# A change to a kernel

A Trainium2 kernel in raw Bass. Each change is traced through the code before it is run; then its result is given, and at the end why.

## The inputs

From the reference program:

~~~python
kernel_name = 'mk_flamingo_gated_d1_seqx_r4_7e94e8'
~~~

The reference program's inputs, by name, type and shape:

~~~text
x: float32 [4, 512, 512]
ctx_1024: float32 [4, 512, 256]
g_xattn: float32 [1]
g_ffn: float32 [1]
L0_xattn_Wq: float32 [128, 256]
L0_xattn_bq: float32 [128]
L0_xattn_Wk: float32 [128, 256]
L0_xattn_bk: float32 [128]
L0_ffn_gate_w: float32 [1408, 512]
L0_ffn_up_w: float32 [1408, 512]
L0_ffn_down_w: float32 [512, 1408]
L0_ffn_gate_s: float32 [1408]
L0_ffn_up_s: float32 [1408]
L0_ffn_down_s: float32 [512]
~~~

## The kernel

This version passes the check below.

~~~python
import concourse.bass as bass
from concourse import mybir
from concourse.alu_op_type import AluOpType as ALU
from contextlib import ExitStack
P = 128
B, S, C, D, F = 4, 512, 256, 128, 1408
T = S // P
CT = C // P
NU = F // P
NP = 3 * T
EPS = 1e-5
HI, LO = 0, 1
Q, K = 0, 1
GATE, UP, DOWN = 0, 1, 2
W3 = 3
WARM_UP = 18
DMA = 16
EVENTS = [("unit", 1), ("unit", 2), ("unit", 3), ("unit", 4), ("unit", 5), ("turn", (0, 1)),
          ("unit", 6), ("turn", (2,)), ("unit", 7), ("turn", (3,)), ("unit", 8), ("unit", 9), ("unit", 10),
          ("unit", NU)]
LAST_EVENTS = [e for e in EVENTS if e[0] == "unit" and e[1] < NU]
NE = len(EVENTS)
NTURN = sum(e[0] == "turn" for e in EVENTS)
STATS_AFTER, NORM_AFTER = 2, 4
def flamingo_kernel(nc, x, xT, ctxT, wqk, bqk, gates, w3, scales, down_s, out):
    f32, f32r, i32 = mybir.dt.float32, mybir.dt.float32r, mybir.dt.int32
    ACT = mybir.ActivationFunctionType
    AX = mybir.AxisListType
    ds = bass.ds
    x_rows = x.rearrange("b (t p) n -> b p t n", p=P)
    out_rows = out.rearrange("b (t p) n -> b p t n", p=P)
    xT_rows = xT.rearrange("b (k p) l -> b p k l", p=P)
    ctxT_rows = ctxT.rearrange("b (c p) s -> b p c s", p=P)
    with ExitStack() as stack:
        def sb(name, shape, dt=f32):
            return stack.enter_context(nc.sbuf_tensor(name, shape, dt))
        def sem(name):
            return stack.enter_context(nc.semaphore(name))
        X = sb("X", [P, B * T, S])
        Whi = sb("Whi", [P, W3, T * F], f32r)
        wraw = sb("wraw", [P, W3, F])
        actT = sb("actT", [P, 2, 2, T, S], f32r)
        mixT = sb("mixT", [P, 2, T, S], f32r)
        work = sb("work", [P, T, S])
        xraw = sb("xraw", [P, T, S])
        craw = sb("craw", [P, CT, S])
        csp = sb("csp", [P, 2, CT, S], f32r)
        qks = sb("qks", [P, 2, 2, S], f32r)
        wqs = sb("wqs", [P, 2, 2, CT, D], f32r)
        dsb = sb("dsb", [P, S])
        ident = sb("ident", [P, P])
        ones = sb("ones", [P, 1])
        half = sb("half", [P, T])
        zero = sb("zero", [P, 1])
        start = sb("start", [P, 2])
        epst = sb("epst", [P, T])
        bias = sb("bias", [P, 2])
        g2 = sb("g2", [P, 2])
        tg = sb("tg", [P, 2])
        usc = sb("usc", [P, 2, NU])
        st = sb("st", [P, T, 6])
        mv = sb("mv", [P, T, 2])
        ve = sb("ve", [P, T])
        rs = sb("rs", [P, T])
        ms = sb("ms", [P, T])
        s1 = sb("s1", [P, B * T])
        nb = sb("nb", [P, B * T])
        nmax = sb("nmax", [P, T])
        rsum = sb("rsum", [P, T])
        rinv = sb("rinv", [P, T])
        odd = sb("odd", [P, NP])
        oddp = sb("oddp", [P, 1])
        flag = sb("flag", [1, 1], i32)
        wqraw = work[:, 0, :]
        hid = work[:, 2:4, :]
        scaled = [work[:, 0, :], work[:, 1, :], wraw[:, 0, F - S:F], wraw[:, 1, F - S:F]]
        Whi_flat = Whi[:, :, :].rearrange("p m f -> p (m f)")
        wlo_gu = csp[:, :, :, :].rearrange("p a c s -> p (a c s)")
        wlo_dn = qks[:, :, :, :].rearrange("p a c s -> p (a c s)")
        actf = actT[:, :, :, :, :].rearrange("p e a k s -> p (e a k s)")
        Xf = X[:, :, :].rearrange("p t n -> p (t n)")
        def fl(ap):
            return ap.bitcast(f32)
        sc = stack.enter_context(nc.psum_tensor("sc", [P, T, S], f32))
        slot = stack.enter_context(nc.psum_tensor("slot", [P, 2, 2, S], f32))
        ctx_in, wqk_in, small_in, xt_in, x_in, const_in = (sem(n) for n in (
            "ctx_in", "wqk_in", "small_in", "xt_in", "x_in", "const_in"))
        w_in = [sem(f"w_in{n}") for n in range(W3)]
        ident_set, ident_ready = sem("ident_set"), sem("ident_ready")
        wqk_hi, wqk_lo, ctx_hi, ctx_lo = sem("wqk_hi"), sem("wqk_lo"), sem("ctx_hi"), sem("ctx_lo")
        proj_done, qk_hi, qk_lo = sem("proj_done"), sem("qk_hi"), sem("qk_lo")
        score_done, max_ready, exp_done, inv_ready, attn_ready = (sem(n) for n in (
            "score_done", "max_ready", "exp_done", "inv_ready", "attn_ready"))
        turned, turned_hi, turned_lo = sem("turned"), sem("turned_hi"), sem("turned_lo")
        xt_hi, xt_lo = sem("xt_hi"), sem("xt_lo")
        stats_raw, stats_ready, pool_step, scale_ready, tanh_ready = (sem(n) for n in (
            "stats_raw", "stats_ready", "pool_step", "scale_ready", "tanh_ready"))
        xt_scaled, const_set = sem("xt_scaled"), sem("const_set")
        shifted, mix_done, mix_free = sem("shifted"), sem("mix_done"), sem("mix_free")
        w_hi, w_checked, odd_summed, odd_total, flag_ready, dsb_ready = (sem(n) for n in (
            "w_hi", "w_checked", "odd_summed", "odd_total", "flag_ready", "dsb_ready"))
        stats2_raw, stats2_ready, rstd2_ready, normed = (sem(n) for n in (
            "stats2_raw", "stats2_ready", "rstd2_ready", "normed"))
        slot_ready, slot_free, silu_done, hid_hi, hid_lo, down_done = (sem(n) for n in (
            "slot_ready", "slot_free", "silu_done", "hid_hi", "hid_lo", "down_done"))
        out_free, bank_done, y_ready, y_last, y_out = (sem(n) for n in ("out_free", "bank_done", "y_ready", "y_last", "y_out"))
        raw_in, wlo_gu_ready, wlo_dn_ready = sem("raw_in"), sem("wlo_gu_ready"), sem("wlo_dn_ready")
        block = stack.enter_context(nc.Block())
        def by_weights(eng, program):
            eng.wait_ge(flag_ready, 1)
            some = eng.value_load(flag[0:1, 0:1], min_val=0, max_val=1)
            with eng.If(some > 0):
                program(True)
            with eng.Else():
                program(False)
        def events(b, last):
            for j, (kind, what) in enumerate(LAST_EVENTS if last else EVENTS):
                yield kind, what, b * NE + 1 + j, (1 + j) % 2
        @block.sync
        def _(sp):
            def load_piece(j, n):
                sp.dma_start(wraw[:, n, :], w3[ds(W3 * j + n, 1)].rearrange("o p f -> (o p) f")).then_inc(w_in[n], DMA)
            sp.dma_start(wqraw.rearrange("p (m c d) -> p m c d", m=2, c=CT),
                         wqk.rearrange("m (c p) d -> p m c d", p=P)).then_inc(wqk_in, DMA)
            sp.dma_start(craw[:, :, :], ctxT_rows[0]).then_inc(ctx_in, DMA)
            sp.dma_start(bias[:, :], bqk).then_inc(small_in, DMA)
            sp.dma_start(g2[:, :], gates.partition_broadcast(P)).then_inc(small_in, DMA)
            def load_context(b):
                sp.wait_ge(ctx_lo, b)
                sp.dma_start(craw[:, :, :], ctxT_rows[ds(b, 1)].rearrange("o p c s -> (o p) c s")).then_inc(ctx_in, DMA)
            def load_x(b):
                sp.wait_ge(x_in, b * DMA)
                sp.dma_start(Xf[:, ds(b * (T * S), T * S)].rearrange("p (t n) -> p t n", n=S),
                             x_rows[ds(b, 1)].rearrange("o p t n -> (o p) t n")).then_inc(x_in, DMA)
            def loads(b, more):
                if more:
                    load_context(b + 2)
                sp.wait_ge(xt_lo, (b + 1) * T)
                sp.dma_start(xraw[:, :, :], xT_rows[ds(b + 1, 1)].rearrange("o p k l -> (o p) k l")).then_inc(xt_in, DMA)
                for n in range(W3):
                    sp.wait_ge(w_checked, b * W3 + n + 1)
                    load_piece(b + 1, n)
                    if n == 0 and more:
                        load_x(b + 2)
            sp.dma_start(xraw[:, :, :], xT_rows[0]).then_inc(xt_in, DMA)
            load_context(1)
            sp.dma_start(X[:, 0:T, :], x_rows[0]).then_inc(x_in, DMA)
            load_piece(0, 0)
            sp.dma_start(usc[:, :, :].rearrange("p a u -> p (a u)"), scales).then_inc(const_in, DMA)
            sp.dma_start(dsb[:, :], down_s.partition_broadcast(P)).then_inc(const_in, DMA)
            load_piece(0, 1)
            load_piece(0, 2)
            load_x(1)
            with sp.Fori(0, B - 2) as b:
                loads(b, True)
            loads(B - 2, False)
            def phase_b(general):
                def raw_weights(b, i):
                    u, c = b * NU + i, (i % NU) * P
                    if not isinstance(b, int) or u > 0:
                        sp.wait_ge(wlo_dn_ready, u)
                    for m in (GATE, UP):
                        sp.dma_start(wraw[:, m, 0:T * P].rearrange("p (k c) -> p k c", c=P),
                                     w3[m * T:(m + 1) * T, :, c:c + P].rearrange("k p c -> p k c")).then_inc(raw_in, DMA)
                    for q in range(T):
                        at = (i % NU) * S + q * P
                        sp.dma_start(wraw[:, DOWN, q * P:(q + 1) * P],
                                     w3[DOWN * T + at // F, :, at % F:at % F + P]).then_inc(raw_in, DMA)
                def batch(b, last):
                    if general:
                        for kind, i, _, _ in events(b, last):
                            if kind == "unit":
                                raw_weights(b, i)
                    if not last:
                        sp.wait_ge(y_ready, (b + 1) * T)
                        sp.dma_start(out_rows[ds(b, 1)].rearrange("o p t n -> (o p) t n"),
                                     Xf[:, ds(b * (T * S), T * S)].rearrange("p (t n) -> p t n", n=S)).then_inc(y_out, DMA)
                    else:
                        for t, done, count in ((0, y_ready, b * T + 1), (1, y_last, 1), (2, y_ready, b * T + 2), (3, y_last, 2)):
                            sp.wait_ge(done, count)
                            sp.dma_start(out_rows[b][:, t, :], X[:, b * T + t, :]).then_inc(y_out, DMA)
                if general:
                    raw_weights(0, 0)
                with sp.Fori(0, B - 1) as b:
                    batch(b, False)
                batch(B - 1, True)
                sp.wait_ge(y_out, (B - 1 + T) * DMA)
            by_weights(sp, phase_b)
        @block.tensor
        def _(pe):
            MM = nc.tensor.matmul
            def project(b):
                pe.wait_ge(ctx_hi, b + 1)
                for m in (Q, K):
                    steps = [(wp, cp, c) for wp, cp in ((HI, HI), (LO, HI), (HI, LO)) for c in range(CT)]
                    for n, (wp, cp, c) in enumerate(steps):
                        if m == Q and n == 2 * CT:
                            pe.wait_ge(ctx_lo, b + 1)
                        last = MM(slot[:, 0, m, :], wqs[:, wp, m, c, :], csp[:, cp, c, :],
                                  start=(n == 0), stop=(n == len(steps) - 1))
                    last.then_inc(proj_done, 1)
            def scores(b):
                pe.wait_ge(qk_lo, 2 * b + 2)
                for t in range(T):
                    for n, (qp, kp) in enumerate(((HI, HI), (LO, HI), (HI, LO))):
                        last = MM(sc[:, t, :], qks[:, qp, Q, t * P:(t + 1) * P], qks[:, kp, K, :],
                                  start=(n == 0), stop=(n == 2))
                    last.then_inc(score_done, 1)
            def turn(bank, src, k):
                for t in range(T):
                    last = nc.tensor.transpose(bank[:, t * P:(t + 1) * P], src[:, t, k * P:(k + 1) * P], ident[:, :])
                return last
            def turn_attention(b):
                pe.wait_ge(attn_ready, (b + 1) * T)
                for k in range(T):
                    last = turn(sc[:, k, :], work, k)
                    if k % 2:
                        last.then_inc(turned, 1)
            def mix(b, t):
                pe.wait_ge(mix_free, b * T + t + 1)
                pe.wait_ge(xt_lo, b * T + t + 1)
                steps = ([(k, xp, HI) for k in range(T) for xp in (HI, LO)] + [(k, HI, LO) for k in range(T)])
                for n, (k, xp, ap) in enumerate(steps):
                    if t == 0 and k % 2 == 0 and xp == HI:
                        pe.wait_ge((turned_hi, turned_lo)[ap], 2 * b + k // 2 + 1)
                    last = MM(slot[:, 1, t % 2, :], actT[:, 0, xp, k, t * P:(t + 1) * P], mixT[:, ap, k, :],
                              start=(n == 0), stop=(n == len(steps) - 1))
                last.then_inc(mix_done, 1)
            pe.wait_ge(ident_ready, 2)
            for n in range(WARM_UP):
                MM(sc[:, 0, 0:P], ident[:, :], ident[:, :], start=True, stop=True)
            pe.wait_ge(wqk_lo, 1)
            project(0)
            scores(0)
            with pe.Fori(0, B - 1) as b:
                turn_attention(b)
                project(b + 1)
                mix(b, 0)
                scores(b + 1)
                for t in range(1, T):
                    mix(b, t)
            turn_attention(B - 1)
            mix(B - 1, 0)
            mix(B - 1, 1)
            pe.wait_ge(normed, T)
            for k in range(T):
                last = turn(sc[:, k, :], xraw, k)
                if k % 2:
                    last.then_inc(turned, 1)
            mix(B - 1, 2)
            mix(B - 1, 3)
            pe.wait_ge(odd_summed, 1)
            MM(slot[0:1, 0, 0, 0:1], oddp[:, 0:1], ones[:, 0:1], start=True, stop=True).then_inc(odd_total, 1)
            def phase_b(general):
                parts = ((HI, HI), (HI, LO), (LO, HI))[:3 if general else 2]
                def gate_up(b, i, s):
                    c, buf = (i % NU) * P, (b + 1 + i // NU) % 2
                    if general:
                        pe.wait_ge(wlo_gu_ready, b * NU + i + 1)
                    for m in (GATE, UP):
                        steps = [(k, wp, ap) for k in range(T) for wp, ap in parts]
                        for n, (k, wp, ap) in enumerate(steps):
                            w = Whi[:, m, k * F + c:k * F + c + P] if wp == HI else wlo_gu[:, (m * T + k) * P:(m * T + k + 1) * P]
                            last = MM(slot[:, s, m, :], w, actf[:, ds(buf * (2 * T * S) + (ap * T + k) * S, S)],
                                      start=(n == 0), stop=(n == len(steps) - 1))
                    last.then_inc(slot_ready, 1)
                def down(b, i, high_first):
                    by_tile = [(t, n) for t in range(T) for n in range(len(parts))]
                    pe.wait_ge(hid_hi if high_first else hid_lo, b * NU + i + 1)
                    if general:
                        pe.wait_ge(wlo_dn_ready, b * NU + i + 1)
                    for step, (t, n) in enumerate(sorted(by_tile, key=lambda tn: tn[1] > 0) if high_first else by_tile):
                        if i == 0 and n == 0:
                            pe.wait_ge(out_free, b * T + t + 1)
                        if high_first and step == T:
                            pe.wait_ge(hid_lo, b * NU + i + 1)
                        wp, hp = parts[n]
                        w = Whi[:, DOWN, i * S:(i + 1) * S] if wp == HI else wlo_dn[:, 0:S]
                        last = MM(sc[:, t, :], mixT[:, hp, i % T, t * P:(t + 1) * P], w,
                                  start=(i == 0 and n == 0), stop=(i == NU - 1 and n == len(parts) - 1))
                        if i == NU - 1 and n == len(parts) - 1:
                            last.then_inc(bank_done, 1)
                    if i < NU - 1:
                        last.then_inc(down_done, 1)
                def batch(b, last):
                    late = last and not general
                    for kind, what, e, s in events(b, last):
                        pe.wait_ge(slot_free, e + 1)
                        if kind == "unit":
                            gate_up(b, what, s)
                            if not (late and what == NU - 2):
                                for i in range(what - (2 if late and what == NU - 1 else 1), what):
                                    down(b, i, False)
                        else:
                            for n, k in enumerate(what):
                                if k == 0:
                                    pe.wait_ge(normed, (b + 2) * T)
                                turned_now = turn(slot[:, s, n, :], xraw, k)
                            turned_now.then_inc(slot_ready, 1)
                    if last:
                        down(b, NU - 1, True)
                pe.wait_ge(out_free, T)
                gate_up(0, 0, 0)
                pe.wait_ge(mix_free, B * T + 2)
                with pe.Fori(0, B - 1) as b:
                    batch(b, False)
                batch(B - 1, True)
            by_weights(pe, phase_b)
        @block.scalar
        def _(act):
            A = nc.scalar.activation
            def context_hi(b):
                act.wait_ge(ctx_in, (b + 1) * DMA)
                if not isinstance(b, int) or b > 0:
                    act.wait_ge(proj_done, 2 * b)
                A(csp[:, HI, :, :], craw[:, :, :], ACT.Copy).then_inc(ctx_hi, 1)
            def project_hi(b, which):
                for m in which:
                    act.wait_ge(proj_done, 2 * b + m + 1)
                    A(qks[:, HI, m, :], slot[:, 0, m, :], ACT.Identity, bias=bias[:, m:m + 1]).then_inc(qk_hi, 1)
            def exp(b):
                for t in range(T):
                    act.wait_ge(max_ready, b * T + t + 1)
                    A(work[:, t, :], sc[:, t, :], ACT.Exp, bias=nmax[:, t:t + 1],
                      accum_out=rsum[:, t:t + 1]).then_inc(exp_done, 1)
            def softmax(b):
                exp(b)
                for t in range(T):
                    act.wait_ge(inv_ready, 2 * b + t // 2 + 1)
                    A(work[:, t, :], work[:, t, :], ACT.Copy, scale=rinv[:, t:t + 1]).then_inc(attn_ready, 1)
            def turned_hi_half(b, h, dst):
                act.wait_ge(turned, 2 * b + h + 1)
                A(dst[:, 2 * h:2 * h + 2, :], sc[:, 2 * h:2 * h + 2, :], ACT.Copy).then_inc(turned_hi, 1)
            def shift(b, tiles):
                act.wait_ge(scale_ready, b + 1)
                for t in tiles:
                    row = Xf[:, ds(b * (T * S) + t * S, S)]
                    A(row, row, ACT.Identity, bias=nb[:, ds(b * T + t, 1)]).then_inc(shifted, 1)
            def weights_hi(j, n):
                act.wait_ge(w_in[n], (j + 1) * DMA)
                A(Whi_flat[:, ds((j * W3 + n) * F, F)], wraw[:, n, :], ACT.Copy).then_inc(w_hi, 1)
            act.wait_ge(wqk_in, DMA)
            A(wqs[:, HI, :, :, :].rearrange("p m c d -> p (m c d)"), wqraw, ACT.Copy).then_inc(wqk_hi, 1)
            context_hi(0)
            act.wait_ge(small_in, 2 * DMA)
            A(tg[:, :], g2[:, :], ACT.Tanh).then_inc(tanh_ready, 1)
            project_hi(0, (Q, K))
            context_hi(1)
            exp(0)
            weights_hi(0, 0)
            def attend(b, more, more2):
                for h in range(2):
                    turned_hi_half(b, h, mixT[:, HI])
                shift(b, (0,))
                if more:
                    project_hi(b + 1, (Q,))
                shift(b, (1,))
                if more:
                    project_hi(b + 1, (K,))
                if more2:
                    context_hi(b + 2)
                weights_hi(b, 1)
                shift(b, (2, 3))
                if more:
                    softmax(b + 1)
                weights_hi(b, 2)
                if more:
                    weights_hi(b + 1, 0)
            with act.Fori(0, B - 2) as b:
                attend(b, True, True)
            attend(B - 2, True, False)
            attend(B - 1, False, False)
            for h in range(2):
                turned_hi_half(B, h, actT[:, 1, HI])
            def phase_b(general):
                def unit(b, i, e, s):
                    act.wait_ge(slot_ready, e + 1)
                    A(craw[:, s, :], slot[:, s, GATE, :], ACT.Silu, scale=usc[:, GATE, i % NU:i % NU + 1]).then_inc(silu_done, 1)
                    act.wait_ge(slot_free, e + 3)
                    A(mixT[:, HI, (i % NU) % T, :], hid[:, s, :], ACT.Copy).then_inc(hid_hi, 1)
                def batch(b, last):
                    for kind, what, e, s in events(b, last):
                        if kind == "unit":
                            unit(b, what, e, s)
                        else:
                            act.wait_ge(slot_ready, e + 1)
                            A(actf[:, ds((b % 2) * (2 * T * S) + (HI * T + what[0]) * S, len(what) * S)],
                              slot[:, s, 0:len(what), :].rearrange("p k s -> p (k s)"), ACT.Copy).then_inc(turned_hi, 1)
                unit(0, 0, 0, 0)
                with act.Fori(0, B - 1) as b:
                    batch(b, False)
                batch(B - 1, True)
            by_weights(act, phase_b)
        @block.vector
        def _(dve):
            V = nc.vector
            def project_lo(b):
                for m in (Q, K):
                    dve.wait_ge(qk_hi, 2 * b + m + 1)
                    V.scalar_tensor_tensor(out=qks[:, LO, m, :], in0=slot[:, 0, m, :], scalar=bias[:, m:m + 1],
                                           in1=fl(qks[:, HI, m, :]), op0=ALU.add, op1=ALU.subtract).then_inc(qk_lo, 1)
            def row_stats(b, tiles, raw):
                for t in tiles:
                    V.bn_stats(st[:, t, :], Xf[:, ds(b * (T * S) + t * S, S)]).then_inc(raw, 1)
            def mean_variance(ready):
                for t in range(T):
                    last = V.bn_aggr(mv[:, t, :], st[:, t, :])
                last.then_inc(ready, 1)
            def softmax_max(b, n):
                for t in range(0, T, n):
                    dve.wait_ge(score_done, b * T + t + n)
                    V.tensor_reduce(nmax[:, t:t + n], sc[:, t:t + n, :], AX.X, ALU.max, negate=True).then_inc(max_ready, n)
            def inverse_sums(b, h):
                dve.wait_ge(exp_done, b * T + 2 * h + 2)
                V.reciprocal(rinv[:, 2 * h:2 * h + 2], rsum[:, 2 * h:2 * h + 2]).then_inc(inv_ready, 1)
            def turned_lo_half(b, h, dst, done, n):
                dve.wait_ge(turned_hi, 2 * b + h + 1)
                V.tensor_tensor(dst[:, LO, 2 * h:2 * h + 2, :], sc[:, 2 * h:2 * h + 2, :],
                                fl(dst[:, HI, 2 * h:2 * h + 2, :]), ALU.subtract).then_inc(done, n)
            def x1(b, t):
                dve.wait_ge(mix_done, b * T + t + 1)
                dve.wait_ge(shifted, b * T + t + 1)
                row = Xf[:, ds(b * (T * S) + t * S, S)]
                V.scalar_tensor_tensor(out=row, in0=slot[:, 1, t % 2, :], scalar=s1[:, ds(b * T + t, 1)],
                                       in1=row, op0=ALU.mult, op1=ALU.add).then_inc(mix_free, 1)
            def weights_check(j, n):
                dve.wait_ge(w_hi, j * W3 + n + 1)
                V.scalar_tensor_tensor(out=wraw[:, n, :], in0=wraw[:, n, :], scalar=1.0,
                                       in1=fl(Whi_flat[:, ds((j * W3 + n) * F, F)]), op0=ALU.mult, op1=ALU.not_equal,
                                       accum_out=odd[:, ds(j * W3 + n, 1)]).then_inc(w_checked, 1)
            def norm(b):
                dve.wait_ge(rstd2_ready, b + 1)
                for t in range(T):
                    V.tensor_scalar(xraw[:, t, :], Xf[:, ds(b * (T * S) + t * S, S)], mv[:, t, 0:1], rs[:, t:t + 1],
                                    ALU.subtract, ALU.mult).then_inc(normed, 1)
            dve.wait_ge(wqk_hi, 1)
            V.tensor_tensor(wqs[:, LO, :, :, :].rearrange("p m c d -> p (m c d)"), wqraw,
                            fl(wqs[:, HI, :, :, :].rearrange("p m c d -> p (m c d)")), ALU.subtract).then_inc(wqk_lo, 1)
            dve.wait_ge(ctx_hi, 1)
            V.tensor_tensor(csp[:, LO, :, :], craw[:, :, :], fl(csp[:, HI, :, :]), ALU.subtract).then_inc(ctx_lo, 1)
            project_lo(0)
            softmax_max(0, 1)
            for h in range(2):
                inverse_sums(0, h)
                dve.wait_ge(inv_ready, h + 1)
                for t in (2 * h, 2 * h + 1):
                    V.tensor_scalar(work[:, t, :], work[:, t, :], rinv[:, t:t + 1], None, ALU.mult).then_inc(attn_ready, 1)
            dve.wait_ge(x_in, DMA)
            row_stats(0, range(T), stats_raw)
            dve.wait_ge(stats_raw, T)
            mean_variance(stats_ready)
            weights_check(0, 0)
            def attend(b):
                for h in range(2):
                    turned_lo_half(b, h, mixT, turned_lo, 1)
                project_lo(b + 1)
                dve.wait_ge(x_in, (b + 2) * DMA)
                dve.wait_ge(scale_ready, b + 1)
                row_stats(b + 1, (0,), stats_raw)
                x1(b, 0)
                row_stats(b + 1, (1,), stats_raw)
                softmax_max(b + 1, 2)
                row_stats(b + 1, (2,), stats_raw)
                inverse_sums(b + 1, 0)
                row_stats(b + 1, (3,), stats_raw)
                inverse_sums(b + 1, 1)
                dve.wait_ge(stats_raw, (b + 2) * T)
                x1(b, 1)
                mean_variance(stats_ready)
                weights_check(b, 1)
                x1(b, 2)
                weights_check(b, 2)
                x1(b, 3)
            with dve.Fori(0, B - 2) as b:
                attend(b)
                weights_check(b + 1, 0)
            attend(B - 2)
            for h in range(2):
                turned_lo_half(B - 1, h, mixT, turned_lo, 1)
            weights_check(B - 1, 0)
            dve.wait_ge(scale_ready, B)
            row_stats(0, range(T), stats2_raw)
            dve.wait_ge(stats2_raw, T)
            mean_variance(stats2_ready)
            x1(B - 1, 0)
            dve.wait_ge(xt_lo, B * T)
            norm(0)
            x1(B - 1, 1)
            weights_check(B - 1, 1)
            for h in range(2):
                turned_lo_half(B, h, actT[:, 1], out_free, 2)
            weights_check(B - 1, 2)
            dve.wait_ge(w_checked, NP)
            V.reduce_sum(oddp[:, :], odd[:, :], AX.X).then_inc(odd_summed, 1)
            x1(B - 1, 2)
            x1(B - 1, 3)
            dve.wait_ge(odd_total, 1)
            V.tensor_scalar(flag[:, :], slot[0:1, 0, 0, 0:1], 0.0, None, ALU.is_gt).then_inc(flag_ready, 1)
            dve.wait_ge(const_in, 2 * DMA)
            V.tensor_scalar(dsb[:, :], dsb[:, :], tg[:, 1:2], None, ALU.mult).then_inc(dsb_ready, 1)
            def phase_b(general):
                def unit(b, i, e, s):
                    if not (isinstance(b, int) and b == 0 and i == 0):
                        dve.wait_ge(hid_lo, b * NU + i)
                    dve.wait_ge(silu_done, b * NU + i + 1)
                    V.scalar_tensor_tensor(out=hid[:, s, :], in0=slot[:, s, UP, :], scalar=usc[:, UP, i % NU:i % NU + 1],
                                           in1=craw[:, s, :], op0=ALU.mult, op1=ALU.mult).then_inc(slot_free, 1)
                    dve.wait_ge(hid_hi, b * NU + i + 1)
                    V.tensor_tensor(mixT[:, LO, (i % NU) % T, :], hid[:, s, :], fl(mixT[:, HI, (i % NU) % T, :]),
                                    ALU.subtract).then_inc(hid_lo, 1)
                def batch(b, last):
                    turns = 0
                    for kind, what, e, s in events(b, last):
                        if kind == "unit":
                            if what == STATS_AFTER + 1 and not last:
                                dve.wait_ge(stats2_raw, (b + 2) * T)
                            unit(b, what, e, s)
                            if what == STATS_AFTER and not last:
                                row_stats(b + 1, range(T), stats2_raw)
                            if what == STATS_AFTER + 1 and not last:
                                mean_variance(stats2_ready)
                            if what == NORM_AFTER and not last:
                                norm(b + 1)
                        else:
                            turns += 1
                            dve.wait_ge(turned_hi, 2 * (B + 1) + b * NTURN + turns)
                            at, n = (b % 2) * (2 * T * S), len(what) * S
                            V.tensor_tensor(actf[:, ds(at + (LO * T + what[0]) * S, n)],
                                            slot[:, s, 0:len(what), :].rearrange("p k s -> p (k s)"),
                                            fl(actf[:, ds(at + (HI * T + what[0]) * S, n)]), ALU.subtract).then_inc(slot_free, 1)
                    if not last:
                        for t in range(T):
                            dve.wait_ge(bank_done, b * T + t + 1)
                            V.tensor_tensor(scaled[t], sc[:, t, :], dsb[:, :], ALU.mult).then_inc(out_free, 1)
                    else:
                        dve.wait_ge(y_ready, b * T)
                        for n, t in enumerate((0, 2, 1, 3)):
                            dve.wait_ge(bank_done, b * T + t + 1)
                            V.tensor_tensor(scaled[t], sc[:, t, :], dsb[:, :], ALU.mult).then_inc(out_free, 1)
                            if t % 2:
                                dve.wait_ge(out_free, (b + 1) * T + n + 1)
                                V.tensor_tensor(X[:, b * T + t, :], X[:, b * T + t, :], scaled[t], ALU.add).then_inc(y_last, 1)
                unit(0, 0, 0, 0)
                dve.wait_ge(dsb_ready, 1)
                with dve.Fori(0, B - 1) as b:
                    batch(b, False)
                batch(B - 1, True)
            by_weights(dve, phase_b)
        @block.gpsimd
        def _(pool):
            G = nc.gpsimd
            G.memset(half[:, :], -0.5)
            G.memset(zero[:, :], 0.0).then_inc(const_set, 1)
            G.memset(epst[:, :], EPS).then_inc(const_set, 1)
            G.memset(ones[:, :], 1.0).then_inc(ident_ready, 1)
            G.memset(start[:, 0:1], 0.0).then_inc(mix_free, 2)
            G.memset(start[:, 1:2], 0.0).then_inc(slot_free, 2)
            G.memset(ident[:, :], 1.0).then_inc(ident_set, 1)
            pool.wait_ge(ident_set, 1)
            G.affine_select(out=ident[:, :], in_=ident[:, :], compare_op=ALU.is_equal, fill=0.0, base=0,
                            pattern=[[-1, P]], channel_multiplier=1).then_inc(ident_ready, 1)
            def split_x(b, t):
                cols = slice(t * P, (t + 1) * P)
                G.tensor_tensor(actT[:, 0, HI, :, cols], xraw[:, :, cols],
                                zero[:, 0:1].unsqueeze(1).to_broadcast([P, T, P]), ALU.add).then_inc(xt_hi, 1)
                pool.wait_ge(xt_hi, b * T + t + 1)
                G.tensor_tensor(actT[:, 0, LO, :, cols], xraw[:, :, cols], fl(actT[:, 0, HI, :, cols]),
                                ALU.subtract).then_inc(xt_lo, 1)
            def context_lo(b):
                pool.wait_ge(ctx_hi, b + 1)
                G.tensor_tensor(csp[:, LO, :, :], craw[:, :, :], fl(csp[:, HI, :, :]), ALU.subtract).then_inc(ctx_lo, 1)
            def rstd(step):
                G.tensor_tensor(ve[:, :], mv[:, :, 1], epst[:, :], ALU.add).then_inc(pool_step, 1)
                pool.wait_ge(pool_step, step)
                return G.tensor_tensor(rs[:, :], ve[:, :], half[:, :], ALU.pow)
            def scale_x(b):
                pool.wait_ge(stats_ready, b + 1)
                rstd(2 * b + 1).then_inc(pool_step, 1)
                G.tensor_scalar(ms[:, :], mv[:, :, 0], -1.0, None, ALU.mult)
                pool.wait_ge(pool_step, 2 * b + 2)
                G.tensor_tensor(s1[:, ds(b * T, T)], rs[:, :], tg[:, 0:1].to_broadcast([P, T]), ALU.mult).then_inc(xt_scaled, 1)
                pool.wait_ge(xt_scaled, b + 1)
                G.tensor_tensor(nb[:, ds(b * T, T)], ms[:, :], s1[:, ds(b * T, T)], ALU.mult).then_inc(scale_ready, 1)
            pool.wait_ge(const_set, 2)
            pool.wait_ge(xt_in, DMA)
            split_x(0, 0)
            split_x(0, 1)
            context_lo(1)
            split_x(0, 2)
            split_x(0, 3)
            pool.wait_ge(tanh_ready, 1)
            scale_x(0)
            def attend(b, more2):
                pool.wait_ge(xt_in, (b + 2) * DMA)
                for t in range(T):
                    pool.wait_ge(mix_done, b * T + t + 1)
                    split_x(b + 1, t)
                    if t == 0:
                        if more2:
                            context_lo(b + 2)
                        scale_x(b + 1)
            with pool.Fori(0, B - 2) as b:
                attend(b, True)
            attend(B - 2, False)
            def rstd2(b):
                pool.wait_ge(stats2_ready, b + 1)
                rstd(2 * B + b + 1).then_inc(rstd2_ready, 1)
            rstd2(0)
            def phase_b(general):
                def low_weights(b, i):
                    u, c = b * NU + i, (i % NU) * P
                    pool.wait_ge(raw_in, (u + 1) * (2 + T) * DMA)
                    if not isinstance(b, int) or u > 0:
                        pool.wait_ge(silu_done, u)
                    for m in (GATE, UP):
                        last = G.tensor_tensor(wlo_gu[:, m * T * P:(m + 1) * T * P].rearrange("p (k c) -> p k c", c=P),
                                               wraw[:, m, 0:T * P].rearrange("p (k c) -> p k c", c=P),
                                               fl(Whi[:, m, :]).rearrange("p (k f) -> p k f", f=F)[:, :, c:c + P], ALU.subtract)
                    last.then_inc(wlo_gu_ready, 1)
                    if i == NU:
                        pool.wait_ge(bank_done, (b + 1) * T)
                    elif i > 0:
                        pool.wait_ge(down_done, b * (NU - 1) + i)
                    G.tensor_tensor(wlo_dn[:, 0:S], wraw[:, DOWN, 0:S], fl(Whi[:, DOWN, (i % NU) * S:(i % NU + 1) * S]),
                                    ALU.subtract).then_inc(wlo_dn_ready, 1)
                def batch(b, last):
                    for kind, what, e, s in events(b, last):
                        if kind == "unit":
                            if general:
                                low_weights(b, what)
                            if what == STATS_AFTER + 2 and not last:
                                rstd2(b + 1)
                    for n, t in enumerate((0, 2) if last else range(T)):
                        pool.wait_ge(out_free, (b + 1) * T + n + 1)
                        row = Xf[:, ds(b * (T * S) + t * S, S)]
                        G.tensor_tensor(row, row, scaled[t], ALU.add).then_inc(y_ready, 1)
                if general:
                    low_weights(0, 0)
                with pool.Fori(0, B - 1) as b:
                    batch(b, False)
                batch(B - 1, True)
            by_weights(pool, phase_b)
def kernel(**inputs):
    import numpy as np
    import concourse.bacc as bacc
    from concourse.bass_utils import run_bass_kernel_spmd
    a = {k: np.asarray(v) for k, v in inputs.items()}
    def rows(w, tiles):
        return w.reshape(tiles, P, -1).transpose(1, 0, 2).reshape(P, -1)
    arrays = {
        "x": a["x"],
        "xT": a["x"].transpose(0, 2, 1),
        "ctxT": a["ctx_1024"].transpose(0, 2, 1),
        "wqk": np.stack([a["L0_xattn_Wq"].T, a["L0_xattn_Wk"].T]),
        "bqk": np.stack([a["L0_xattn_bq"], a["L0_xattn_bk"]], axis=1),
        "gates": np.concatenate([a["g_xattn"], a["g_ffn"]]),
        "w3": np.concatenate([rows(a[f"L0_ffn_{w}_w"].T, n).reshape(P, T, F).transpose(1, 0, 2)
                              for w, n in (("gate", T), ("up", T), ("down", NU))]),
        "scales": np.concatenate([a["L0_ffn_gate_s"].reshape(NU, P).T, a["L0_ffn_up_s"].reshape(NU, P).T], axis=1),
        "down_s": a["L0_ffn_down_s"],
    }
    arrays = {k: np.ascontiguousarray(v) for k, v in arrays.items()}
    nc = bacc.Bacc("TRN2", target_bir_lowering=False, num_devices=1)
    args = [nc.dram_tensor(k, v.shape, mybir.dt.from_np(v.dtype), kind="ExternalInput").ap() for k, v in arrays.items()]
    out = nc.dram_tensor("out", (B, S, S), mybir.dt.float32, kind="ExternalOutput").ap()
    flamingo_kernel(nc, *args, out)
    return run_bass_kernel_spmd(nc, [arrays], core_ids=[0]).results[0]["out"]
~~~

## The check

Each version is built for the chip and then run in the instruction-level simulator with its race detector on. The run must end, and the outputs must be finite and agree with the reference within bounds. A version can fail by a data race, a semaphore race, a deadlock, NaN or inf, wrong values, a read of memory that it has not written, or a refusal by the build. The simulator fills memory that was never written with NaN and refuses most reads of bytes that still belong to an earlier tile. The race detector takes semaphore waits and drains, with what follows from them, as order. Queue order serves between TensorE's matmuls and transposes, except in the row-tile case below; on another engine it does not order a compute instruction's write after an earlier compute instruction's read, whatever the distance. It also counts as data races, when nothing orders them, two engines on one PSUM bank and 32-partition quadrant, reads included; two matmuls from different row tiles of one tiling mode into one bank and quadrant; and two Pool instructions in which different Q7 cores both read or both write the same 16 partitions, the cores being counted from each operand's start partition. A wait on an engine's compute instruction covers its earlier compute instructions. Most reads of SBUF or PSUM bytes last written under another tensor's name are refused, padding included.

## Change 1, to the kernel above

~~~diff
--- before.py
+++ after.py
@@ -96,7 +96,7 @@
         stats_raw, stats_ready, pool_step, scale_ready, tanh_ready = (sem(n) for n in (
             "stats_raw", "stats_ready", "pool_step", "scale_ready", "tanh_ready"))
         xt_scaled, const_set = sem("xt_scaled"), sem("const_set")
-        shifted, mix_done, mix_free = sem("shifted"), sem("mix_done"), sem("mix_free")
+        x1_added, mix_scaled, shifted, mix_done, mix_free = sem("x1_added"), sem("mix_scaled"), sem("shifted"), sem("mix_done"), sem("mix_free")
         w_hi, w_checked, odd_summed, odd_total, flag_ready, dsb_ready = (sem(n) for n in (
             "w_hi", "w_checked", "odd_summed", "odd_total", "flag_ready", "dsb_ready"))
         stats2_raw, stats2_ready, rstd2_ready, normed = (sem(n) for n in (
@@ -242,27 +242,34 @@
             turn_attention(B - 1)
             mix(B - 1, 0)
             mix(B - 1, 1)
+            mix(B - 1, 2)
+            mix(B - 1, 3)
             pe.wait_ge(normed, T)
             for k in range(T):
                 last = turn(sc[:, k, :], xraw, k)
                 if k % 2:
                     last.then_inc(turned, 1)
-            mix(B - 1, 2)
-            mix(B - 1, 3)
             pe.wait_ge(odd_summed, 1)
             MM(slot[0:1, 0, 0, 0:1], oddp[:, 0:1], ones[:, 0:1], start=True, stop=True).then_inc(odd_total, 1)
             def phase_b(general):
                 parts = ((HI, HI), (HI, LO), (LO, HI))[:3 if general else 2]
-                def gate_up(b, i, s):
+                def gate_up(b, i, s, first=False):
                     c, buf = (i % NU) * P, (b + 1 + i // NU) % 2
                     if general:
                         pe.wait_ge(wlo_gu_ready, b * NU + i + 1)
-                    for m in (GATE, UP):
-                        steps = [(k, wp, ap) for k in range(T) for wp, ap in parts]
-                        for n, (k, wp, ap) in enumerate(steps):
-                            w = Whi[:, m, k * F + c:k * F + c + P] if wp == HI else wlo_gu[:, (m * T + k) * P:(m * T + k + 1) * P]
-                            last = MM(slot[:, s, m, :], w, actf[:, ds(buf * (2 * T * S) + (ap * T + k) * S, S)],
-                                      start=(n == 0), stop=(n == len(steps) - 1))
+                    steps = [(m, k, n) for m in (GATE, UP) for k in range(T) for n in range(len(parts))]
+                    if first:
+                        steps.sort(key=lambda step: (step[2], step[1]))
+                    for m, k, n in steps:
+                        wp, ap = parts[n]
+                        if first and m == GATE and k % 2 == 0 and n < 2:
+                            if ap == HI:
+                                pe.wait_ge(turned_hi, 2 * B + k // 2 + 1)
+                            else:
+                                pe.wait_ge(out_free, k + 2)
+                        w = Whi[:, m, k * F + c:k * F + c + P] if wp == HI else wlo_gu[:, (m * T + k) * P:(m * T + k + 1) * P]
+                        last = MM(slot[:, s, m, :], w, actf[:, ds(buf * (2 * T * S) + (ap * T + k) * S, S)],
+                                  start=(k == 0 and n == 0), stop=(k == T - 1 and n == len(parts) - 1))
                     last.then_inc(slot_ready, 1)
                 def down(b, i, high_first):
                     by_tile = [(t, n) for t in range(T) for n in range(len(parts))]
@@ -299,9 +306,8 @@
                             turned_now.then_inc(slot_ready, 1)
                     if last:
                         down(b, NU - 1, True)
-                pe.wait_ge(out_free, T)
-                gate_up(0, 0, 0)
-                pe.wait_ge(mix_free, B * T + 2)
+                gate_up(0, 0, 0, first=True)
+                pe.wait_ge(mix_scaled, 2)
                 with pe.Fori(0, B - 1) as b:
                     batch(b, False)
                 batch(B - 1, True)
@@ -314,8 +320,8 @@
                 if not isinstance(b, int) or b > 0:
                     act.wait_ge(proj_done, 2 * b)
                 A(csp[:, HI, :, :], craw[:, :, :], ACT.Copy).then_inc(ctx_hi, 1)
-            def project_hi(b, which):
-                for m in which:
+            def project_hi(b):
+                for m in (Q, K):
                     act.wait_ge(proj_done, 2 * b + m + 1)
                     A(qks[:, HI, m, :], slot[:, 0, m, :], ACT.Identity, bias=bias[:, m:m + 1]).then_inc(qk_hi, 1)
             def exp(b):
@@ -344,24 +350,21 @@
             context_hi(0)
             act.wait_ge(small_in, 2 * DMA)
             A(tg[:, :], g2[:, :], ACT.Tanh).then_inc(tanh_ready, 1)
-            project_hi(0, (Q, K))
+            project_hi(0)
             context_hi(1)
             exp(0)
             weights_hi(0, 0)
             def attend(b, more, more2):
                 for h in range(2):
                     turned_hi_half(b, h, mixT[:, HI])
-                shift(b, (0,))
                 if more:
-                    project_hi(b + 1, (Q,))
-                shift(b, (1,))
-                if more:
-                    project_hi(b + 1, (K,))
+                    project_hi(b + 1)
+                shift(b, (0, 1))
                 if more2:
                     context_hi(b + 2)
                 weights_hi(b, 1)
-                shift(b, (2, 3))
                 if more:
+                    shift(b, (2, 3))
                     softmax(b + 1)
                 weights_hi(b, 2)
                 if more:
@@ -370,6 +373,12 @@
                 attend(b, True, True)
             attend(B - 2, True, False)
             attend(B - 1, False, False)
+            def scaled_mix(t):
+                act.wait_ge(mix_done, (B - 1) * T + t + 1)
+                A(work[:, t - 2, :], slot[:, 1, t % 2, :], ACT.Identity, bias=nb[:, (B - 1) * T + t:(B - 1) * T + t + 1],
+                  scale=s1[:, (B - 1) * T + t:(B - 1) * T + t + 1]).then_inc(mix_scaled, 1)
+            scaled_mix(2)
+            scaled_mix(3)
             for h in range(2):
                 turned_hi_half(B, h, actT[:, 1, HI])
             def phase_b(general):
@@ -449,11 +458,11 @@
             row_stats(0, range(T), stats_raw)
             dve.wait_ge(stats_raw, T)
             mean_variance(stats_ready)
-            weights_check(0, 0)
             def attend(b):
                 for h in range(2):
                     turned_lo_half(b, h, mixT, turned_lo, 1)
                 project_lo(b + 1)
+                weights_check(b, 0)
                 dve.wait_ge(x_in, (b + 2) * DMA)
                 dve.wait_ge(scale_ready, b + 1)
                 row_stats(b + 1, (0,), stats_raw)
@@ -471,31 +480,27 @@
                 x1(b, 2)
                 weights_check(b, 2)
                 x1(b, 3)
-            with dve.Fori(0, B - 2) as b:
+            with dve.Fori(0, B - 1) as b:
                 attend(b)
-                weights_check(b + 1, 0)
-            attend(B - 2)
             for h in range(2):
                 turned_lo_half(B - 1, h, mixT, turned_lo, 1)
             weights_check(B - 1, 0)
+            x1(B - 1, 0)
             dve.wait_ge(scale_ready, B)
             row_stats(0, range(T), stats2_raw)
             dve.wait_ge(stats2_raw, T)
             mean_variance(stats2_ready)
-            x1(B - 1, 0)
+            x1(B - 1, 1)
+            weights_check(B - 1, 1)
             dve.wait_ge(xt_lo, B * T)
             norm(0)
-            x1(B - 1, 1)
-            weights_check(B - 1, 1)
-            for h in range(2):
-                turned_lo_half(B, h, actT[:, 1], out_free, 2)
             weights_check(B - 1, 2)
             dve.wait_ge(w_checked, NP)
             V.reduce_sum(oddp[:, :], odd[:, :], AX.X).then_inc(odd_summed, 1)
-            x1(B - 1, 2)
-            x1(B - 1, 3)
+            turned_lo_half(B, 0, actT[:, 1], out_free, 2)
             dve.wait_ge(odd_total, 1)
             V.tensor_scalar(flag[:, :], slot[0:1, 0, 0, 0:1], 0.0, None, ALU.is_gt).then_inc(flag_ready, 1)
+            turned_lo_half(B, 1, actT[:, 1], out_free, 2)
             dve.wait_ge(const_in, 2 * DMA)
             V.tensor_scalar(dsb[:, :], dsb[:, :], tg[:, 1:2], None, ALU.mult).then_inc(dsb_ready, 1)
             def phase_b(general):
@@ -542,6 +547,7 @@
                                 V.tensor_tensor(X[:, b * T + t, :], X[:, b * T + t, :], scaled[t], ALU.add).then_inc(y_last, 1)
                 unit(0, 0, 0, 0)
                 dve.wait_ge(dsb_ready, 1)
+                dve.wait_ge(x1_added, 2)
                 with dve.Fori(0, B - 1) as b:
                     batch(b, False)
                 batch(B - 1, True)
@@ -606,6 +612,10 @@
                 pool.wait_ge(stats2_ready, b + 1)
                 rstd(2 * B + b + 1).then_inc(rstd2_ready, 1)
             rstd2(0)
+            for t in (2, 3):
+                pool.wait_ge(mix_scaled, t - 1)
+                row = X[:, (B - 1) * T + t, :]
+                G.tensor_tensor(row, row, work[:, t - 2, :], ALU.add).then_inc(x1_added, 1)
             def phase_b(general):
                 def low_weights(b, i):
                     u, c = b * NU + i, (i % NU) * P
~~~

### Trace

**Step 1. The hunks, in order.**
- Semaphores: two new names, `x1_added` and `mix_scaled`.
- PE: `mix(B - 1, 2)` and `mix(B - 1, 3)` move ahead of the `normed` wait and the four turns into `sc`.
- PE: `gate_up` gets `first`, a sorted step order and waits on `turned_hi` and `out_free` inside; start/stop are restated by `k` and `n`.
- PE: the waits `out_free, T` and `mix_free, B * T + 2` go, and `mix_scaled, 2` comes.
- ACT: `project_hi` does both halves before `shift(b, (0, 1))`; `shift(b, (2, 3))` runs only if `more`.
- ACT: `scaled_mix(2)` and `scaled_mix(3)` read `slot[:, 1, 0]` and `slot[:, 1, 1]`, and write `work[:, 0]` and `work[:, 1]`.
- DVE: `weights_check(b, 0)` moves into `attend`; the tail is reordered and `x1(B - 1, 2)`, `x1(B - 1, 3)` go; `x1_added, 2` is awaited before the phase B loop.
- Pool: after `rstd2(0)`, two adds into `X[:, 14]` and `X[:, 15]`.

**Step 2. Semaphore budget.** The list held 62 semaphores and becomes 64. The Trainium skill's overview gives 256 per NeuronCore, so space is not an issue.

**Step 3. mix_free and the moved mixes.** `mix(b, t)` waits `mix_free, b * T + t + 1`. Pool gives 2 at the start and each `x1` gives 1. Twelve come from batches 0 to 2, so 14 before batch 3; `x1(3,0)` makes 15 and `x1(3,1)` makes 16. `mix(3,2)` needs 15, `mix(3,3)` needs 16. Both are reachable without the removed `x1` calls. The only larger wait, 18, was deleted with them.

Can the PE now stall ahead of `normed`? `x1(3,1)` comes on DVE after `mean_variance(stats2_ready)` and before `norm(0)`, and needs `mix_done` 14 and `shifted` 14. Neither depends on `normed`. No cycle.

**Step 4. shifted.** In batches 0 to 2 ACT raises it four times each, to 12. In batch 3 `shift(b, (0, 1))` raises it to 13 and 14. `x1(3,0)` wants 13 and `x1(3,1)` wants 14. Nothing wants 15 or 16 any more.

`x1(3,0)` now precedes DVE's own `scale_ready, B` wait. Is `s1` for batch 3 ordered before it? `shift` begins with `act.wait_ge(scale_ready, b + 1)`, so `shifted` 13 carries `scale_ready` 4. Closed.

**Step 5. ACT order in attend.** `project_hi(b + 1)` waits `proj_done` 2b+3 and 2b+4. The PE gets there from `turn_attention(b)`, with `ctx_hi` b+2 and `ctx_lo` b+2 already supplied in the previous trip. Then `shift` waits `scale_ready` b+1, from Pool's previous trip. `context_hi(b + 2)` follows with `proj_done` 2(b+2), met. Pool's `context_lo(b + 2)` waits on that `ctx_hi`, and nothing ahead of it on ACT needs that `context_lo`. Trips 0, 1 and 2 all go through.

Banks: ACT reads `slot[:, 0, Q]` while the PE may write `slot[:, 0, K]`; each is 512 fp32, a whole bank, so they are distinct.

**Step 6. weights_check(b, 0) in attend.** It waits `w_hi` 3b+1. For b=0 ACT ran `weights_hi(0, 0)` before `attend`; for b=1 and 2 it runs at the end of ACT's preceding trip, after `load_piece(b, 0)`, which waits `w_checked` 3(b-1)+1.

Could the `x_in` wait just below it starve? Trip 1 wants 48. `load_x(2)` is issued in `loads(0)` after `w_checked` 1, which trip 0 produced. Trip 2 wants 64, from `load_x(3)` after `w_checked` 4, produced in trip 1. DVE issues checks in the order 0, 1, 2, so the count keeps its meaning. The last `weights_check(3, 0)` stands alone after the loop: 12 checks, matching `NP`.

**Step 7. DVE tail.** `row_stats(0, ...)` overwrites `st`, last read by the `bn_aggr` for batch 3. `dve.wait_ge(scale_ready, B)` implies `stats_ready` 4, so that read is over. The same wait covers Pool's reads of `mv` before `mean_variance` rewrites it. `norm(0)` writes `xraw`; `xt_lo, B * T` stands just before. It reads `mv` under `rstd2_ready`, which follows `stats2_ready`.

`turned_lo_half(B, 0)` waits `turned_hi` 9. ACT's part follows `scaled_mix(3)`, needing `mix_done` 16, which the PE reaches before `normed`. The PE's odd-sum matmul comes after the turns and needs `odd_summed`, raised earlier on DVE. `odd_total` therefore arrives. The second half waits `turned_hi` 10, independent of the flag.

**Step 8. scaled_mix.** The row used to become X + nb + s1·mix. Now `work` holds s1·mix + nb, and Pool adds it to an unshifted X. `shift` skips tiles 2 and 3 in batch 3, so nb enters once. The ScalarE page of the Trainium skill gives func(scale·in + bias) with [128,1] operands and PSUM reads, so the operands are legal.

Is `work[:, 0:2]` still being read? Its last reader is `turn_attention(3)`; ACT has waited `turned` 8 in `attend(3)`. `nb` and `s1` are ordered by ACT's own `scale_ready` 4. The reads wait `mix_done` 15 and 16; the PE's next write to `slot[:, 1]` comes after `mix_scaled, 2`.

**Step 9. Pool adds.** `mix_scaled` 1 and 2 gate `work[:, 0]` and `work[:, 1]`. X rows 14 and 15 were last read by `row_stats(3)`, which Pool passed through `stats_ready` 4. All operands are SBUF fp32 from partition 0, so cores keep their own partitions.

Readers: `norm(3)`, `row_stats(3)` and the final adds. DVE has `x1_added, 2` before its loop; Pool's final add on row 14 waits `out_free`, raised by DVE after that wait. The DVE writes to `scaled[0]` and `scaled[1]`, which alias `work[:, 0:2]`, also come after it. `unit(0, 0, 0, 0)` runs earlier, but touches `work[:, 2]` only.

**Step 10. gate_up with first.** The order becomes n, then k, with GATE before UP. For n=0: GATE k=0 waits `turned_hi` 9, k=2 waits 10. For n=1 the part is LO: k=0 waits `out_free` 2, k=2 waits 4. DVE raises `out_free` by 2 per half, giving exactly 2 and 4. For n=2 HI is already present.

Start falls at k=0, n=0, the first step of each bank; stop at k=3 and the last n, the final one. GATE and UP interleave in separate banks, so neither start clears the other's bits. Without `first` the old order is unchanged.

Does removing `out_free, T` expose `sc`? `down` for i=0 waits `out_free` t+1, and the LO wait of 4 has passed anyway. `slot[:, 0, 0]` with the flag read: the PE enters after `flag_ready`.

**Step 11. Weighing.** No open fault remains. The riskiest new access is ACT's write of `work[:, 0:2]`, read by Pool and reused as `scaled`; `dve.wait_ge(x1_added, 2)` closes its far end and ACT's `turned` wait its near end. The forecast is that the version should pass.

Verdict before the run: it passes the check (chance of passing: 90 in 100).

### Result

The version passed the check.

## Why change 1 passed

A near version failed with a semaphore race:

~~~text
SemaphoreRace: Activation (I-2803) increments semaphore 138:mix_free from 16 to 17 and is not ordered after PE (I-651)'s wait for it >= 16, which can be met by DVE (I-3432) (incremented it to 16) and also by this update: on hardware the wait may pass after either.
~~~

From that version to this one (the hunks that bear on the fault; 5 others are left out):

~~~diff
--- before.py
+++ after.py
@@ -97,5 +97,5 @@
             "stats_raw", "stats_ready", "pool_step", "scale_ready", "tanh_ready"))
         xt_scaled, const_set = sem("xt_scaled"), sem("const_set")
-        x1_added, shifted, mix_done, mix_free = sem("x1_added"), sem("shifted"), sem("mix_done"), sem("mix_free")
+        x1_added, mix_scaled, shifted, mix_done, mix_free = sem("x1_added"), sem("mix_scaled"), sem("shifted"), sem("mix_done"), sem("mix_free")
         w_hi, w_checked, odd_summed, odd_total, flag_ready, dsb_ready = (sem(n) for n in (
             "w_hi", "w_checked", "odd_summed", "odd_total", "flag_ready", "dsb_ready"))
@@ -308,5 +308,5 @@
                         down(b, NU - 1, True)
                 gate_up(0, 0, 0, first=True)
-                pe.wait_ge(mix_free, B * T + 2)
+                pe.wait_ge(mix_scaled, 2)
                 with pe.Fori(0, B - 1) as b:
                     batch(b, False)
@@ -380,5 +377,5 @@
                 act.wait_ge(mix_done, (B - 1) * T + t + 1)
                 A(work[:, t - 2, :], slot[:, 1, t % 2, :], ACT.Identity, bias=nb[:, (B - 1) * T + t:(B - 1) * T + t + 1],
-                  scale=s1[:, (B - 1) * T + t:(B - 1) * T + t + 1]).then_inc(mix_free, 1)
+                  scale=s1[:, (B - 1) * T + t:(B - 1) * T + t + 1]).then_inc(mix_scaled, 1)
             scaled_mix(2)
             scaled_mix(3)
@@ -619,5 +614,5 @@
             rstd2(0)
             for t in (2, 3):
-                pool.wait_ge(mix_free, (B - 1) * T + t + 1 + 2)
+                pool.wait_ge(mix_scaled, t - 1)
                 row = X[:, (B - 1) * T + t, :]
                 G.tensor_tensor(row, row, work[:, t - 2, :], ALU.add).then_inc(x1_added, 1)
~~~

The easiest place to break was the release of `slot[:, 1, :]` at the end of phase A. ACT's `scaled_mix` now empties the last two mixes, where DVE's `x1` did before.

In the near version that instruction ended `.then_inc(mix_free, 1)`. ACT's `scaled_mix(2)` waits only for `mix_done` 15, raised by `mix(3, 2)`. The PE then waits in `mix(3, 3)` for `mix_free` 16 = 3 * 4 + 3 + 1, which DVE's `x1(3, 1)` is meant to supply. Nothing puts ACT's increment after that wait, or after the increment of `x1(3, 1)` that the wait counts. ACT could supply the sixteenth count, and `mix(3, 3)` could overwrite `slot[:, 1, 1]` while `x1(3, 1)` still reads it. The rule behind the message: an increment that can also meet a `>=` wait must be ordered after it, or after the increments that the wait counts. Its ACT instruction is likely `scaled_mix(2)` and its PE wait the one in `mix(3, 3)`. The overwrite itself was not run.

The line `.then_inc(mix_scaled, 1)` removes this. `mix_free` then gets 2 from Pool's start memset and 14 from DVE, 16 in all. Only ACT raises `mix_scaled`: Pool waits for 1 and 2, and `pe.wait_ge(mix_scaled, 2)` guards the reuse of both banks.

On a chip. No chip run of this version is shown, and a pass in the simulator leaves that open.

The trace in hindsight. The forecast was right. Step 3 came nearest to the cause: it recounts `mix_free` as 2 + 12 + 2 = 16 and sees that the wait for 18 is gone. Step 8 supplies the other half, `mix_scaled, 2` before the PE's next write to `slot[:, 1]`. Neither step asks whether one semaphore could be raised by two engines while a wait on it is pending, which is the risk the near version shows. Step 11 names the `work[:, 0:2]` reuse as riskiest, a sound check but not that risk. The result settles, for the simulator, the moved checks of step 6 and the reordered starts of step 10. No step rested on left-out lines.

To carry over. When the emptying of a PSUM slot moves to another engine, check whether its increment goes to a semaphore on which an earlier wait, meant for the first engine's count, may still be pending, with nothing that orders the new increment after those the wait counts; a separate semaphore raised by that one engine removes the ambiguity.
